# A change to a kernel

A Trainium2 kernel in Tile. Each change is traced through the code before it is run; then its result is given, and at the end why.

## The reference

~~~python
import numpy as np
import jax
import jax.numpy as jnp
def _softmax(x, axis=-1):
    return jax.nn.softmax(x, axis=axis)
def _gelu(x):
    return jax.nn.gelu(x, approximate=True)
def _silu(x):
    return jax.nn.silu(x)
def _sigmoid(x):
    return jax.nn.sigmoid(x)
def _layernorm(x, axis=-1, eps=1e-05):
    m = jnp.mean(x, axis=axis, keepdims=True)
    v = jnp.var(x, axis=axis, keepdims=True)
    return (x - m) / jnp.sqrt(v + eps)
def _scatter_add(tgt, idx, src, axis=0):
    return tgt.at[idx].add(src)
def _segment_sum(src, seg, n):
    return jax.ops.segment_sum(src, seg, n)
kernel_name = 'mk_adaln_d1_jaxref_r4_99c1df'
def setup_inputs(seed: int=0):
    np.random.seed(seed)
    _w = jnp.asarray
    def _L0_attn_setup():
        import jax, jax.numpy as jnp
        import numpy as np
        INPUT_SIZE = 256
        STATE_SIZE = 256
        OUTPUT_SIZE = 256
        key = jax.random.key(seed)
        ks = jax.random.split(key, 8)
        B, T = (8, 512)
        u = jax.random.normal(ks[0], (B, T, INPUT_SIZE), dtype=jnp.float32)
        log_A = jax.random.normal(ks[1], (STATE_SIZE,), dtype=jnp.float32) * 0.5
        sB = 1.0 / np.sqrt(INPUT_SIZE)
        sC = 1.0 / np.sqrt(STATE_SIZE)
        sD = 1.0 / np.sqrt(INPUT_SIZE)
        W_B = jax.random.uniform(ks[2], (STATE_SIZE, INPUT_SIZE), jnp.float32, -sB, sB)
        b_B = jax.random.uniform(ks[3], (STATE_SIZE,), jnp.float32, -sB, sB)
        W_C = jax.random.uniform(ks[4], (OUTPUT_SIZE, STATE_SIZE), jnp.float32, -sC, sC)
        b_C = jax.random.uniform(ks[5], (OUTPUT_SIZE,), jnp.float32, -sC, sC)
        W_D = jax.random.uniform(ks[6], (OUTPUT_SIZE, INPUT_SIZE), jnp.float32, -sD, sD)
        b_D = jax.random.uniform(ks[7], (OUTPUT_SIZE,), jnp.float32, -sD, sD)
        log_dt = jnp.full((1,), -1.0, dtype=jnp.float32)
        return {'u': u, 'log_A': log_A, 'W_B': W_B, 'b_B': b_B, 'W_C': W_C, 'b_C': b_C, 'W_D': W_D, 'b_D': b_D, 'log_dt': log_dt}
    _L0_attn_in = _L0_attn_setup()
    def _L0_ffn_setup():
        import jax, jax.numpy as jnp
        import numpy as np
        import math
        BETA = 0.9
        THRESHOLD = 1.0
        NUM_STEPS = 5
        ALPHA = 2.0
        @jax.custom_vjp
        def spike_fn(u):
            return (u > 0).astype(u.dtype)
        def _spike_fwd(u):
            return (spike_fn(u), u)
        def _spike_bwd(u, g):
            s = jnp.pi / 2.0 * ALPHA * u
            return (g * (ALPHA / 2.0) / (1.0 + s * s),)
        spike_fn.defvjp(_spike_fwd, _spike_bwd)
        key = jax.random.key(seed)
        k1, k2, k3 = jax.random.split(key, 3)
        n_embd = 256
        x = jax.random.normal(k1, (4, 512, n_embd), dtype=jnp.float32)
        W_fc = jax.random.normal(k2, (4 * n_embd, n_embd), dtype=jnp.float32) / math.sqrt(n_embd)
        W_proj = jax.random.normal(k3, (n_embd, 4 * n_embd), dtype=jnp.float32) / math.sqrt(4 * n_embd)
        return {'x': x, 'W_fc': W_fc, 'W_proj': W_proj}
    _L0_ffn_in = _L0_ffn_setup()
    _L0_c = _w((lambda *s: np.random.randn(*s).astype(np.float32) * 0.05)(16, 256))
    _L0_wmod = _w((lambda *s: np.random.randn(*s).astype(np.float32) * 0.05)(256, 6 * 256) * 256 ** (-0.5))
    _d = {'L0_attn_u': _L0_attn_in['u'], 'L0_attn_log_A': _L0_attn_in['log_A'], 'L0_attn_W_B': _L0_attn_in['W_B'], 'L0_attn_b_B': _L0_attn_in['b_B'], 'L0_attn_W_C': _L0_attn_in['W_C'], 'L0_attn_b_C': _L0_attn_in['b_C'], 'L0_attn_W_D': _L0_attn_in['W_D'], 'L0_attn_b_D': _L0_attn_in['b_D'], 'L0_attn_log_dt': _L0_attn_in['log_dt'], 'L0_ffn_W_fc': _L0_ffn_in['W_fc'], 'L0_ffn_W_proj': _L0_ffn_in['W_proj'], 'L0_c': _L0_c, 'L0_wmod': _L0_wmod}
    _x0 = _d['L0_attn_u']
    _d['L0_attn_u'] = jax.random.normal(jax.random.fold_in(jax.random.key(seed), 1), (16, 1024, 256), dtype=_x0.dtype)
    del _x0
    return _d
def reference(L0_attn_u, L0_attn_log_A, L0_attn_W_B, L0_attn_b_B, L0_attn_W_C, L0_attn_b_C, L0_attn_W_D, L0_attn_b_D, L0_attn_log_dt, L0_ffn_W_fc, L0_ffn_W_proj, L0_c, L0_wmod):
    def _L0_attn_ref(u, log_A, W_B, b_B, W_C, b_C, W_D, b_D, log_dt):
        import jax, jax.numpy as jnp
        import numpy as np
        INPUT_SIZE = 256
        STATE_SIZE = 256
        OUTPUT_SIZE = 256
        dt = jnp.exp(log_dt)
        A = -jnp.exp(log_A)
        A_bar = jnp.exp(A * dt)
        Bu = (jnp.einsum('bti,ni->btn', u, W_B) + b_B) * dt
        Bu_t = jnp.swapaxes(Bu, 0, 1)
        def step(x, bu):
            x = A_bar * x + bu
            return (x, x)
        x0 = jnp.zeros((u.shape[0], A_bar.shape[0]), dtype=u.dtype)
        _, xs = jax.lax.scan(step, x0, Bu_t)
        xs = jnp.swapaxes(xs, 0, 1)
        y = jnp.einsum('btn,on->bto', xs, W_C) + b_C + jnp.einsum('bti,oi->bto', u, W_D) + b_D
        return y
    def _L0_ffn_ref(x, W_fc, W_proj):
        import jax, jax.numpy as jnp
        import numpy as np
        import math
        BETA = 0.9
        THRESHOLD = 1.0
        NUM_STEPS = 5
        ALPHA = 2.0
        @jax.custom_vjp
        def spike_fn(u):
            return (u > 0).astype(u.dtype)
        def _spike_fwd(u):
            return (spike_fn(u), u)
        def _spike_bwd(u, g):
            s = jnp.pi / 2.0 * ALPHA * u
            return (g * (ALPHA / 2.0) / (1.0 + s * s),)
        spike_fn.defvjp(_spike_fwd, _spike_bwd)
        h = jnp.square(jax.nn.relu(jnp.einsum('bsd,fd->bsf', x, W_fc)))
        y = jnp.einsum('bsf,df->bsd', h, W_proj)
        def step(mem, _):
            reset = jax.lax.stop_gradient(spike_fn(mem - THRESHOLD))
            mem_new = BETA * mem + y - reset * THRESHOLD
            spk = spike_fn(mem_new - THRESHOLD)
            return (mem_new, spk)
        mem0 = jnp.zeros_like(y)
        _, spks = jax.lax.scan(step, mem0, None, length=NUM_STEPS)
        return jnp.sum(spks, axis=0) / NUM_STEPS
    x = L0_attn_u
    mod = (_silu(L0_c) @ L0_wmod).reshape(L0_c.shape[0], 6, 1, -1)
    sa, ca, ga, sb, cb, gb = (mod[:, 0], mod[:, 1], mod[:, 2], mod[:, 3], mod[:, 4], mod[:, 5])
    ga = (2 * (ga >= 0) - 1) * jnp.maximum(jnp.abs(ga), 0.25)
    gb = (2 * (gb >= 0) - 1) * jnp.maximum(jnp.abs(gb), 0.25)
    h = _layernorm(x, axis=-1) * (1 + ca) + sa
    x = x + ga * _L0_attn_ref(h, L0_attn_log_A, L0_attn_W_B, L0_attn_b_B, L0_attn_W_C, L0_attn_b_C, L0_attn_W_D, L0_attn_b_D, L0_attn_log_dt)
    h = _layernorm(x, axis=-1) * (1 + cb) + sb
    x = x + gb * _L0_ffn_ref(h, L0_ffn_W_fc, L0_ffn_W_proj)
    return x
_drawn_inputs = setup_inputs
def setup_inputs(seed=0):
    import zlib
    import numpy as np
    out = dict(_drawn_inputs(seed))
    spreads = {}
    factors = {'L0_attn_log_A': 3.858, 'L0_attn_b_B': 6.731, 'L0_attn_b_C': 5.537, 'L0_attn_b_D': 5.578}
    for name, (base, spread) in spreads.items():
        noise = np.random.default_rng([zlib.crc32(name.encode()), seed]).standard_normal(out[name].shape)
        drawn = base * np.exp(spread * noise) if base else spread * noise
        out[name] = jnp.asarray(drawn.astype(out[name].dtype))
    for name, factor in factors.items():
        out[name] = (out[name] * factor).astype(out[name].dtype)
    return out
~~~

## The kernel

This version passes the check below.

~~~python
from contextlib import ExitStack
import numpy as np
import concourse.bass as bass
import concourse.tile as tile
from concourse import mybir
from concourse._compat import with_exitstack
from concourse.masks import make_identity
F32 = mybir.dt.float32
F32R = mybir.dt.float32r
AF = mybir.ActivationFunctionType
ALU = mybir.AluOpType
PSUM = bass.MemoryType.PSUM
P = 128
D = 256
KD = D // P
FF = 1024
KF = FF // P
NB = 16
T = 1024
TT = 512
SUB = TT // P
TILES = NB * T // TT
EPS = 1e-5
HIDB = 4
OB = 3
BETA, THRESHOLD, STEPS = 0.9, 1.0, 5
def spikes(y):
    one, mem, count = np.float32(THRESHOLD), np.float32(0), 0
    for _ in range(STEPS):
        reset = np.float32(mem - one > 0)
        mem = np.float32(np.float32(np.float32(BETA) * mem) + y) - reset * one
        count += int(mem - one > 0)
    return count
def spike_levels():
    levels = []
    for k in range(1, STEPS + 1):
        lo, hi = 0, int(np.float32(4.0).view(np.int32))
        while hi - lo > 1:
            mid = (lo + hi) // 2
            if spikes(np.int32(mid).view(np.float32)) < k:
                lo = mid
            else:
                hi = mid
        levels.append(float(np.int32(lo).view(np.float32)))
    return levels
class InOrder:
    def __init__(self, tc, engine):
        self.tc, self.engine = tc, engine
    def __getattr__(self, name):
        issue = getattr(self.engine, name)
        def issue_in_order(*args, **kwargs):
            return self.tc.keep_in_program_order(issue(*args, **kwargs))
        return issue_in_order
@with_exitstack
def adaln_kernel(ctx: ExitStack, tc: tile.TileContext, x, xq, w_bT, w_cT, w_dT, b_CD, w_fcT, w_projT,
                 cols, wmod, out):
    nc = tc.nc
    V, S, PE, G, Q = (InOrder(tc, e) for e in (nc.vector, nc.scalar, nc.tensor, nc.gpsimd, nc.sync))
    levels = spike_levels()
    const = ctx.enter_context(tc.tile_pool(name="const", bufs=1))
    dram = ctx.enter_context(tc.tile_pool(name="dram", bufs=1, space=bass.MemoryType.DRAM))
    io = ctx.enter_context(tc.tile_pool(name="io", bufs=2))
    work = ctx.enter_context(tc.tile_pool(name="work", bufs=2))
    small = ctx.enter_context(tc.tile_pool(name="small", bufs=4))
    ps_f = ctx.enter_context(tc.tile_pool(name="ps_f", bufs=4, space=PSUM))
    ps_y = ctx.enter_context(tc.tile_pool(name="ps_y", bufs=2, space=PSUM))
    ps_p = ctx.enter_context(tc.tile_pool(name="ps_p", bufs=2, space=PSUM))
    def split(hi, lo, src, E=V):
        S.activation(hi, src, AF.Copy)
        E.tensor_tensor(lo, src, hi.bitcast(F32), ALU.subtract)
    xts, xqs, bcs, gbs = {}, {}, {}, {}
    def load(t):
        if t >= TILES:
            return
        xts[t] = io.tile([P, SUB, D], F32, tag="x", name=f"x_{t}", bufs=3)
        Q.dma_start(out=xts[t], in_=x[t])
    def load_q(t):
        if t >= TILES:
            return
        xqs[t] = io.tile([P, SUB, D], F32, tag="xq", name=f"xq_{t}", bufs=2)
        Q.dma_start(out=xqs[t], in_=xq[t])
    col = const.tile([P, KD * NB + 2 * KD + 1], F32, name="col")
    Q.dma_start(out=col, in_=cols)
    cs = col[:, 0:KD * NB].rearrange("p (k b) -> p k b", k=KD)
    la = col[:, KD * NB:KD * NB + KD]
    bb = col[:, KD * NB + KD:KD * NB + 2 * KD]
    ldt = col[:, KD * NB + 2 * KD:]
    wm1 = work.tile([P, KD, 3 * D], F32, tag="hid", name="wm1", bufs=HIDB)
    wm2 = work.tile([P, KD, 3 * D], F32, tag="hid", name="wm2", bufs=HIDB)
    wm_v = wmod.rearrange("(k p) n -> p k n", p=P)
    load(0)
    Q.dma_start(out=wm1[:, :, 0:D], in_=wm_v[:, :, 0:D])
    fb, fcm, fd = (work.tile([P, KD, D], F32, tag="relu", name=n, bufs=3) for n in ("fb", "fc", "fd"))
    Q.dma_start(out=fb, in_=w_bT.rearrange("(k p) n -> p k n", p=P))
    Q.dma_start(out=wm1[:, :, D:2 * D], in_=wm_v[:, :, D:2 * D])
    Q.dma_start(out=fd, in_=w_dT.rearrange("(k p) n -> p k n", p=P))
    Q.dma_start(out=wm1[:, :, 2 * D:], in_=wm_v[:, :, 2 * D:3 * D])
    spare = work.tile([NB, 8, D], F32, tag="hid", name="spare", bufs=HIDB)
    bcd, rows = spare[0:2, 0], spare[:, 2:5]
    Q.dma_start(out=fcm, in_=w_cT.rearrange("(k p) n -> p k n", p=P))
    Q.dma_start(out=bcd, in_=b_CD.rearrange("(n d) -> n d", n=2))
    load(1)
    Q.dma_start(out=wm2, in_=wm_v[:, :, 3 * D:])
    ff = work.tile([P, KD, FF], F32, tag="hid", name="ff", bufs=HIDB)
    Q.dma_start(out=ff, in_=w_fcT.rearrange("(k p) n -> p k n", p=P))
    load_q(2)
    load(2)
    load_q(3)
    ident = const.tile([P, P], F32, name="ident")
    make_identity(nc, ident)
    first = const.tile([NB, P], F32, name="first")
    G.memset(first, 0.0)
    G.memset(first[0:1], 1.0)
    ones = const.tile([2, NB], F32, name="ones")
    G.memset(ones, 1.0)
    wb = const.tile([P, 2, KD, D], F32R, name="wb")
    wc = const.tile([P, 2, KD, D], F32R, name="wc")
    wd = const.tile([P, 2, KD, D], F32R, name="wd")
    wf = const.tile([P, 2, KD, FF], F32R, name="wf")
    wp = const.tile([P, 2, KF, D], F32R, name="wp")
    bias_b = const.tile([P, KD, NB], F32, name="bias_b")
    bias_f = const.tile([P, KF, NB], F32, name="bias_f")
    s1 = const.tile([P, KD, NB], F32, name="s1")
    s2 = const.tile([P, KD, NB], F32, name="s2")
    sa = const.tile([P, KD, NB], F32, name="sa")
    sb = const.tile([P, KD, NB], F32, name="sb")
    sil = const.tile([P, KD, NB], F32, name="sil")
    edt = const.tile([P, 1], F32, name="edt")
    ea = const.tile([P, KD], F32, name="ea")
    z = const.tile([P, KD], F32, name="z")
    abar = const.tile([P, KD], F32, name="abar")
    rows_a = dram.tile([NB, 2 * D], F32, name="rows_a")
    rows_g = dram.tile([NB, D], F32, name="rows_g")
    def silu_c():
        S.activation(sil, cs, AF.Exp, scale=-1.0)
        S.activation(edt, ldt, AF.Exp)
        S.activation(ea, la, AF.Exp)
        V.tensor_scalar(sil, sil, 1.0, None, ALU.add)
        V.reciprocal(sil, sil)
        V.tensor_tensor(sil, sil, cs, ALU.mult)
    def decay_steps():
        yield V.tensor_scalar(z, ea, edt, -1.0, ALU.mult, ALU.mult)
        yield V.tensor_scalar(z, z, -104.0, 1.0 / 256, ALU.max, ALU.mult)
        factor, r = 1.0, z
        for n in range(9, 1, -1):
            factor *= n
            yield V.scalar_tensor_tensor(abar, r, factor, z, ALU.add, ALU.mult)
            r = abar
        yield V.tensor_scalar(abar, abar, 1.0 / factor, None, ALU.mult)
        for _ in range(8):
            yield V.scalar_tensor_tensor(abar, abar, 2.0, abar, ALU.add, ALU.mult)
        yield V.tensor_scalar(abar, abar, 1.0, None, ALU.add)
    steps = decay_steps()
    def decay(n):
        for _ in range(n):
            next(steps, None)
    def columns(wm, which, name):
        ps = ps_f.tile([P, KD, NB], F32, tag="ps_f", name=f"ps_{name}")
        for m in range(KD):
            at = which * D + m * P
            for k in range(KD):
                PE.matmul(ps[:, m], lhsT=wm[:, k, at:at + P], rhs=sil[:, k], start=k == 0, stop=k == KD - 1)
        return ps
    def gate(wm, name):
        ps = ps_f.tile([NB, D], F32, tag="ps_f", name=f"ps_{name}")
        for k in range(KD):
            PE.matmul(ps, lhsT=sil[:, k], rhs=wm[:, k, 2 * D:], start=k == 0, stop=k == KD - 1)
        return ps
    def gate_rows(ps, row, factor):
        up = spare[:, 6]
        S.activation(up, ps, AF.Abs)
        V.tensor_scalar(up, up, 0.25, factor, ALU.max, ALU.mult)
        V.tensor_scalar(row, ps, 0.0, 2.0, ALU.is_ge, ALU.mult)
        V.scalar_tensor_tensor(row, row, -1.0, up, ALU.add, ALU.mult)
    def load_rows(b):
        bc = io.tile([P, 2, D], F32, tag="bc", name=f"bc_{b}", bufs=2)
        Q.dma_start(
            out=bc.rearrange("p n d -> p (n d)"),
            in_=rows_a[b:b + 1, :].rearrange("o e -> (o e)").partition_broadcast(P),
        )
        bcs[b] = bc
    def load_gb(b):
        gb = io.tile([P, 1, D], F32, tag="gb", name=f"gb_{b}", bufs=2)
        Q.dma_start(
            out=gb[:, 0],
            in_=rows_g[b:b + 1, :].rearrange("o e -> (o e)").partition_broadcast(P),
        )
        gbs[b] = gb
    PASSES = ((0, 0), (1, 0), (0, 1))
    def products(ps, w, v, first, last, stationary_w, passes=PASSES, shared=False):
        for n, (i, j) in enumerate(passes):
            for k in range(2):
                a, c = w(i, k), v(j, k)
                PE.matmul(ps, lhsT=a if stationary_w else c, rhs=c if stationary_w else a,
                          start=first and n == 0 and k == 0, stop=last and n == len(passes) - 1 and k == 1,
                          skip_group_check=shared)
    norms = {}
    class Norm:
        pass
    def moments(key, src, between=lambda: None, blocks=range(SUB)):
        if key not in norms:
            n = norms[key] = Norm()
            n.sts = [small.tile([P, 6], F32, tag=f"st{s}{key[0]}", name=f"st_{key}_{s}", bufs=2)
                     for s in range(SUB)]
        for s in blocks:
            V.bn_stats(norms[key].sts[s], src[:, s])
            between()
    def aggregate(key):
        n = norms[key]
        n.mv = small.tile([P, SUB, 2], F32, tag="mv", name=f"mv_{key}")
        for s in range(SUB):
            V.bn_aggr(n.mv[:, s], n.sts[s])
    def root_in(key, E):
        n = norms[key]
        n.v = small.tile([P, SUB], F32, tag="v", name=f"v_{key}")
        n.m = small.tile([P, SUB], F32, tag="m", name=f"m_{key}")
        E.tensor_scalar(n.v, n.mv[:, :, 1], EPS, 1.0, ALU.add, ALU.mult)
        E.tensor_scalar(n.m, n.mv[:, :, 0], -1.0, 1.0, ALU.mult, ALU.mult)
    def root(key):
        n = norms[key]
        n.q = small.tile([P, SUB], F32, tag="q", name=f"q_{key}")
        S.activation(n.q, n.v, AF.Sqrt)
    def root_inverse(key):
        q = norms[key].q
        V.reciprocal(q, q)
    def newton(key, E, between=lambda: None):
        n = norms[key]
        n.e = small.tile([P, SUB], F32, tag="e", name=f"e_{key}")
        n.r = small.tile([P, SUB], F32, tag="r", name=f"r_{key}")
        E.tensor_tensor(n.e, n.q, n.q, ALU.mult)
        between()
        E.tensor_tensor(n.e, n.e, n.v, ALU.mult)
        between()
        E.tensor_scalar(n.e, n.e, -0.5, 1.5, ALU.mult, ALU.add)
        between()
        E.tensor_tensor(n.r, n.q, n.e, ALU.mult)
        between()
        E.tensor_tensor(n.m, n.m, n.r, ALU.mult)
    def normalise(key, src):
        n = norms.pop(key)
        xn = work.tile([P, SUB, D], F32, tag="xn", name=f"xn_{key}", bufs=3)
        for s in range(SUB):
            S.activation(xn[:, s], src[:, s], AF.Identity, bias=n.m[:, s:s + 1], scale=n.r[:, s:s + 1])
        xns[key] = xn
    def normalise_by(key, src, engines):
        n = norms.pop(key)
        xn = work.tile([P, SUB, D], F32, tag="xn", name=f"xn_{key}", bufs=3)
        for s, E in enumerate(engines):
            if E is S:
                S.activation(xn[:, s], src[:, s], AF.Identity, bias=n.m[:, s:s + 1], scale=n.r[:, s:s + 1])
            else:
                E.tensor_scalar(xn[:, s], src[:, s], n.r[:, s:s + 1], n.m[:, s:s + 1], ALU.mult, ALU.add)
        xns[key] = xn
    def hop(key):
        w = work.tile([P, D // 32, SUB, 32], F32, tag="xn", name=f"w_{key}", bufs=3)
        V.transpose(w.rearrange("p j s u -> p s j u"),
                    xns.pop(key).rearrange("p s (j r) -> p s j r", r=32))
        d = dram.tile([D, TT], F32, tag=f"hop_{key[0]}", name=f"hop_{key}", bufs=2)
        dv = d.rearrange("(j r) (q c) -> q r j c", r=32, q=P // 32)
        for q in range(P // 32):
            Q.dma_start(out=dv[q], in_=w[32 * q:32 * q + 32].rearrange("r j s u -> r j (s u)"))
        v = work.tile([P, KD, TT], F32, tag="turned", name=f"v_{key}", bufs=3)
        Q.dma_start(out=v, in_=d.rearrange("(k p) t -> p k t", p=P))
        vs[key] = v
    def scale_of(key):
        t = int(key[1:])
        return (s1 if key[0] == "a" else s2)[:, :, t // 2:t // 2 + 1]
    def scaled_hi(key, src):
        hs[key] = work.tile([P, 2, KD, TT], F32R, tag="h", name=f"h_{key}", bufs=3)
        scale = scale_of(key)
        for k in range(KD):
            S.activation(hs[key][:, 0, k], src(k), AF.Identity, scale=scale[:, k])
    def scaled_lo(key, src):
        h, scale = hs[key], scale_of(key)
        for k in range(KD):
            V.scalar_tensor_tensor(h[:, 1, k], src(k), scale[:, k], h[:, 0, k].bitcast(F32),
                                   ALU.mult, ALU.subtract)
    def turned_hi(key):
        scaled_hi(key, lambda k: vs[key][:, k])
    def turned_lo(key):
        scaled_lo(key, lambda k: vs[key][:, k])
        vs.pop(key)
    pts = {}
    def transpose(key, pool=ps_f, tag="ps_f"):
        xn = xns.pop(key)
        for k in range(KD):
            ps = pts[key, k] = pool.tile([P, TT], F32, tag=tag, name=f"pt_{key}_{k}")
            for s in range(SUB):
                PE.transpose(ps[:, s * P:(s + 1) * P], xn[:, s, k * P:(k + 1) * P], ident)
    ys, vs, xns, hs, xbs, xss, xsps, x1s, relus, hids, accs, outs = ({} for _ in range(12))
    def residual(t, half, E=G):
        b = t // 2
        xt = xbs[t] = xts[t]
        xt = xt[:, 2 * half:2 * half + 2]
        E.tensor_tensor(xt, xt, bcs[b][:, 1:2].to_broadcast([P, 2, D]), ALU.add)
    pbs = {}
    def state_input(t):
        h = hs[f"a{t}"]
        for m in range(KD):
            ps = pbs[t, m] = ps_f.tile([P, TT], F32, tag="ps_f", name=f"pb_{t}_{m}")
            products(ps, lambda i, k: wb[:, i, k, m * P:(m + 1) * P], lambda j, k: h[:, j, k], True, True, True)
    bus = {}
    def state_bias(t, blocks=range(KD)):
        b = t // 2
        for m in blocks:
            bu = bus[t, m] = work.tile([P, TT], F32, tag="bu", name=f"bu_{t}_{m}")
            S.activation(bu, pbs.pop((t, m)), AF.Identity, bias=bias_b[:, m, b:b + 1])
    def state_scan(t, blocks=range(KD)):
        if t not in xss:
            xss[t] = work.tile([P, KD, TT], F32, tag="xs", name=f"xs_{t}")
        for m in blocks:
            V.tensor_tensor_scan(xss[t][:, m], abar[:, m:m + 1].to_broadcast([P, TT]), bus.pop((t, m)),
                                 xss[t - 1][:, m, TT - 1:TT] if t % 2 else 0.0, ALU.mult, ALU.add)
    def state_hi(t, blocks=slice(0, KD)):
        if t not in xsps:
            xsps[t] = work.tile([P, 2, KD, TT], F32R, tag="xsp", name=f"xsp_{t}", bufs=1)
        S.activation(xsps[t][:, 0, blocks], xss[t][:, blocks], AF.Copy)
    def state_lo(t, blocks=slice(0, KD)):
        V.tensor_tensor(xsps[t][:, 1, blocks], xss[t][:, blocks], xsps[t][:, 0, blocks].bitcast(F32),
                        ALU.subtract)
    def mix_part(t, g, w, a, first, last):
        for late in range(2):
            for j in range(2):
                cols = slice((2 * g + j) * P, (2 * g + j + 1) * P)
                products(ys[t, g][:, j], lambda i, k: w[:, i, k], lambda i, k: a[:, i, k, cols],
                         first and j == 0 and not late, last and late == 1, False,
                         PASSES[2:] if late else PASSES[:2], True)
    def mix_h(t, g):
        if g == 0:
            x1s[t] = work.tile([P, SUB, D], F32, tag="x1", name=f"x1_{t}", bufs=4)
        ys[t, g] = ps_y.tile([P, 2, D], F32, tag="ps_y", name=f"py_{t}_{g}")
        mix_part(t, g, wd, hs[f"a{t}"], True, False)
    def mix_xs(t, g):
        mix_part(t, g, wc, xsps[t], False, True)
    def mix_out(t, g):
        b = t // 2
        dst = x1s[t][:, 2 * g:2 * g + 2]
        V.tensor_tensor(dst, ys.pop((t, g)), bcs[b][:, 0:1].to_broadcast([P, 2, D]), ALU.mult)
        V.tensor_tensor(dst, dst, xbs[t][:, 2 * g:2 * g + 2], ALU.add)
    def expand_begin(t, pair):
        b, h2 = t // 2, hs[f"b{t}"]
        a = relus[t, pair] = work.tile([P, 2, TT], F32, tag="relu", name=f"a_{t}_{pair}", bufs=3)
        ps = [ps_f.tile([P, TT], F32, tag="ps_f", name=f"pf_{t}_{2 * pair + j}") for j in range(2)]
        for j in range(2):
            m = 2 * pair + j
            products(ps[j], lambda i, k: wf[:, i, k, m * P:(m + 1) * P], lambda i, k: h2[:, i, k], True, True, True)
        def rest(part):
            if part == 0:
                for j in range(2):
                    src, dst = ps[j], a[:, j]
                    if t:
                        src = src.rearrange("p (q s u) -> p s q u", q=P // 32, s=SUB)
                        dst = dst.rearrange("p (s q u) -> p s q u", q=P // 32, s=SUB)
                    S.activation(dst, src, AF.Relu, bias=bias_f[:, 2 * pair + j, b:b + 1])
                S.activation(a, a, AF.Square)
            else:
                hid = hids[t, pair] = work.tile([P, 2, 2, TT], F32R, tag="hid", name=f"hid_{t}_{pair}", bufs=HIDB)
                S.activation(hid[:, 0], a, AF.Copy)
        return rest
    def expand(t, pair):
        rest = expand_begin(t, pair)
        rest(0)
        rest(1)
    def hidden_lo(t, pair):
        hid = hids[t, pair]
        V.tensor_tensor(hid[:, 1], relus.pop((t, pair)), hid[:, 0].bitcast(F32), ALU.subtract)
    def contract_part(acc, hid, pair, block, first, passes=PASSES):
        at = slice(block * P, (block + 1) * P)
        products(acc, lambda i, k: wp[:, i, 2 * pair + k], lambda i, k: hid[:, i, k, at],
                 first and pair == 0, pair == KF // 2 - 1 and passes[-1] == PASSES[-1], False, passes, True)
    def contract(t, pair):
        for passes in (PASSES[:2], PASSES[2:]):
            for g in range(SUB // 2):
                if (t, g) not in accs:
                    accs[t, g] = ps_p.tile([P, 2, D], F32, tag="ps_p", name=f"pp_{t}_{g}")
                for j in range(2):
                    contract_part(accs[t, g][:, j], hids[t, pair], pair, 2 * g + j, j == 0 and len(passes) == 2,
                                  passes)
    def spike(t, ps, s):
        n = ps.shape[1]
        o = outs[t, s] = work.tile([P, n, D], F32, tag="o", name=f"o_{t}_{s}", bufs=OB)
        V.tensor_scalar(o, ps, levels[0], None, ALU.is_gt)
        for level in levels[1:]:
            V.scalar_tensor_tensor(o, ps, level, o, ALU.is_gt, ALU.add)
    def output(t, s, E):
        b = t // 2
        o = outs.pop((t, s))
        n = o.shape[1]
        E.tensor_tensor(o, o, gbs[b].to_broadcast([P, n, D]), ALU.mult)
        E.tensor_tensor(o, o, x1s[t][:, s:s + n], ALU.add)
        Q.dma_start(out=out[t, :, s:s + n], in_=o)
    def last_tile(t):
        b, h2 = t // 2, hs[f"b{t}"]
        half = TT // 2
        hid = [work.tile([P, 2, 2, TT], F32R, tag="hid", name=f"hid_{t}_{pair}", bufs=HIDB)
               for pair in range(KF // 2)]
        def expand_half(g, pair):
            a = work.tile([P, 2, half], F32, tag="relu", name=f"a_{t}_{pair}_{g}", bufs=3)
            for j in range(2):
                m = 2 * pair + j
                ps = ps_f.tile([P, half], F32, tag="ps_f", name=f"pf_{t}_{m}_{g}")
                products(ps, lambda i, k: wf[:, i, k, m * P:(m + 1) * P],
                         lambda i, k: h2[:, i, k].rearrange("p (q s u) -> p s q u", q=P // 32, s=SUB)
                         [:, 2 * g:2 * g + 2], True, True, True)
                S.activation(a[:, j], ps, AF.Relu, bias=bias_f[:, m, b:b + 1])
            S.activation(a, a, AF.Square)
            at = slice(g * half, (g + 1) * half)
            split(hid[pair][:, 0, :, at], hid[pair][:, 1, :, at], a)
        acc = ps_p.tile([P, 2, D], F32, tag="ps_p", name=f"pp_{t}_0")
        for pair in range(KF // 2):
            expand_half(0, pair)
        for pair in range(KF // 2):
            expand_half(1, pair)
            for s in range(2):
                contract_part(acc[:, s], hid[pair], pair, s, s == 0)
        spike(t, acc, 0)
        output(t, 0, G)
        late = {}
        for s, pool, tag in ((2, ps_p, "ps_p"), (3, ps_y, "ps_y")):
            late[s] = pool.tile([P, 1, D], F32, tag=tag, name=f"pp_{t}_{s}")
        for s, pairs in ((2, (0, 1, 2)), (3, (0, 1)), (2, (3,)), (3, (2, 3))):
            for pair in pairs:
                contract_part(late[s][:, 0], hid[pair], pair, s, True)
            if 3 in pairs:
                spike(t, late[s], s)
                output(t, s, G if s == 2 else V)
    def halves(w, wt, n, at):
        S.activation(w[:, 0, n, at], wt[:, n, at], AF.Copy)
    def halves_lo(w, wt, n, at, E):
        E.tensor_tensor(w[:, 1, n, at], wt[:, n, at], w[:, 0, n, at].bitcast(F32), ALU.subtract)
    def fc(pair):
        return slice(None), slice(2 * pair * P, (2 * pair + 2) * P)
    def proj(pair):
        return slice(2 * pair, 2 * pair + 2), slice(None)
    zero = work.tile([P, TT], F32, tag="turned", name="zero", bufs=3)
    V.memset(zero, 0.0)
    ps_zero = ps_y.tile([P, TT], F32, tag="ps_y", name="ps_zero")
    def run_idle(n):
        PE.matmul(ps_zero[:, 0:n], lhsT=zero[:, 0:P], rhs=zero[:, 0:n], start=True, stop=True)
    for _ in range(2):
        run_idle(TT)
    silu_c()
    S.activation(sa[:, 0, 0:1], edt, AF.Sqrt)
    ps_sa = columns(wm1, 0, "sa")
    decay(6)
    moments("a0", xts[0], between=lambda: decay(1))
    aggregate("a0")
    root_in("a0", V)
    root("a0")
    S.activation(sa, ps_sa, AF.Copy)
    decay(1)
    ps_ca = columns(wm1, 1, "ca")
    ps_bb = ps_p.tile([P, KD, NB], F32, tag="ps_p", name="ps_bb")
    for m in range(KD):
        for k in range(KD):
            PE.matmul(ps_bb[:, m], lhsT=fb[:, k, m * P:(m + 1) * P], rhs=sa[:, k],
                      start=k == 0, stop=k == KD - 1)
    S.activation(wb[:, 0], fb, AF.Identity, scale=edt)
    S.activation(wd[:, 0], fd, AF.Copy)
    root_inverse("a0")
    newton("a0", V, lambda: decay(1))
    normalise_by("a0", xts[0], (V, S, V, S))
    V.tensor_scalar(s1, ps_ca, 1.0, None, ALU.add)
    V.scalar_tensor_tensor(wb[:, 1], fb, edt, wb[:, 0].bitcast(F32), ALU.mult, ALU.subtract)
    transpose("a0")
    decay(2)
    for m in range(KD):
        V.tensor_scalar(bias_b[:, m], ps_bb[:, m], bb[:, m:m + 1], edt, ALU.add, ALU.mult)
    decay(8)
    scaled_hi("a0", lambda k: pts["a0", k])
    ps_ga = gate(wm1, "ga")
    scaled_lo("a0", lambda k: pts["a0", k])
    V.tensor_tensor(wd[:, 1], fd, wd[:, 0].bitcast(F32), ALU.subtract)
    gate_rows(ps_ga, rows[:, 0], 1.0)
    S.activation(wc[:, 0], fcm, AF.Copy)
    state_input(0)
    ps_bd = ps_p.tile([NB, D], F32, tag="ps_p", name="ps_bd")
    PE.matmul(ps_bd, lhsT=ones, rhs=bcd, start=True, stop=False)
    for k in range(KD):
        PE.matmul(ps_bd, lhsT=sa[:, k], rhs=fd[:, k], start=False, stop=k == KD - 1)
    state_bias(0)
    state_scan(0, (0,))
    V.tensor_tensor(rows[:, 1], ps_bd, rows[:, 0], ALU.mult)
    Q.dma_start(out=rows_a, in_=rows[:, 0:2].rearrange("b n d -> b (n d)"))
    load_rows(1)
    mix_h(0, 0)
    ps_bc = ps_p.tile([P, 2, D], F32, tag="ps_p", name="ps_bc")
    PE.matmul(ps_bc.rearrange("p n d -> p (n d)"), lhsT=first, rhs=rows[:, 0:2].rearrange("b n d -> b (n d)"),
              start=True, stop=True)
    mix_h(0, 1)
    state_hi(0, slice(0, 1))
    state_scan(0, (1,))
    state_lo(0, slice(0, 1))
    V.tensor_tensor(wc[:, 1], fcm, wc[:, 0].bitcast(F32), ALU.subtract)
    state_hi(0, slice(1, 2))
    bcs[0] = io.tile([P, 2, D], F32, tag="bc", name="bc_0", bufs=2)
    S.activation(bcs[0], ps_bc, AF.Copy)
    state_lo(0, slice(1, 2))
    for half in range(2):
        residual(0, half, V)
    mix_xs(0, 0)
    mix_out(0, 0)
    moments("b0", x1s[0], blocks=(0, 1))
    mix_xs(0, 1)
    mix_out(0, 1)
    ps_cb = columns(wm2, 1, "cb")
    ps_sb = columns(wm2, 0, "sb")
    S.activation(sb, ps_sb, AF.Copy)
    moments("b0", x1s[0], blocks=(2, 3))
    aggregate("b0")
    root_in("b0", V)
    root("b0")
    halves(wf, ff, *fc(0))
    moments("a1", xts[1], blocks=(0, 1))
    root_inverse("b0")
    newton("b0", V)
    V.tensor_scalar(s2, ps_cb, 1.0, None, ALU.add)
    normalise_by("b0", x1s[0], (V, S, V, S))
    halves_lo(wf, ff, *fc(0), V)
    ps_gb = gate(wm2, "gb")
    ps_bf = ps_p.tile([P, KF, NB], F32, tag="ps_p", name="ps_bf")
    def shift_f(*blocks):
        for m in blocks:
            for k in range(KD):
                PE.matmul(ps_bf[:, m], lhsT=ff[:, k, m * P:(m + 1) * P], rhs=sb[:, k],
                          start=k == 0, stop=k == KD - 1)
    shift_f(0, 1, 2, 3, 4)
    transpose("b0")
    shift_f(5, 6, 7)
    halves(wf, ff, *fc(1))
    halves_lo(wf, ff, *fc(1), G)
    moments("a1", xts[1], blocks=(2, 3))
    aggregate("a1")
    root_in("a1", V)
    scaled_hi("b0", lambda k: pts["b0", k])
    scaled_lo("b0", lambda k: pts["b0", k])
    root("a1")
    V.tensor_copy(bias_f, ps_bf)
    root_inverse("a1")
    newton("a1", V)
    normalise_by("a1", xts[1], (V, S, V, S))
    fp = work.tile([P, KF, D], F32, tag="hid", name="fp", bufs=HIDB)
    Q.dma_start(out=fp, in_=w_projT.rearrange("(k p) n -> p k n", p=P))
    load(3)
    gate_rows(ps_gb, rows[:, 2], 1.0 / STEPS)
    Q.dma_start(out=rows_g, in_=rows[:, 2])
    def first_period():
        load_gb(0)
        r0 = expand_begin(0, 0)
        r0(0)
        halves(wf, ff, *fc(2))
        halves_lo(wf, ff, *fc(2), G)
        moments("a2", xqs[2])
        aggregate("a2")
        root_in("a2", V)
        r1 = expand_begin(0, 1)
        root("a2")
        transpose("a1", ps_p, "ps_p")
        r2 = expand_begin(0, 2)
        root_inverse("a2")
        newton("a2", G)
        scaled_hi("a1", lambda k: pts["a1", k])
        scaled_lo("a1", lambda k: pts["a1", k])
        r0(1)
        for half in range(2):
            residual(1, half)
        hidden_lo(0, 0)
        normalise("a2", xqs[2])
        hop("a2")
        load_q(4)
        halves(wp, fp, *proj(0))
        halves_lo(wp, fp, *proj(0), G)
        state_input(1)
        r1(0)
        state_bias(1)
        state_scan(1)
        for g in range(2):
            mix_h(1, g)
        r1(1)
        hidden_lo(0, 1)
        state_hi(1)
        state_lo(1)
        contract(0, 0)
        r2(0)
        halves(wp, fp, *proj(1))
        halves_lo(wp, fp, *proj(1), G)
        halves(wf, ff, *fc(3))
        halves_lo(wf, ff, *fc(3), G)
        moments("a3", xqs[3])
        aggregate("a3")
        root_in("a3", V)
        root("a3")
        root_inverse("a3")
        newton("a3", G)
        r2(1)
        for g in range(2):
            mix_xs(1, g)
        turned_hi("a2")
        hidden_lo(0, 2)
        for g in range(2):
            mix_out(1, g)
        turned_lo("a2")
        contract(0, 1)
        normalise("a3", xqs[3])
        hop("a3")
        load_q(5)
        moments("b1", x1s[1])
        aggregate("b1")
        root_in("b1", V)
        root("b1")
        root_inverse("b1")
        newton("b1", G)
        for half in range(2):
            residual(2, half)
        state_input(2)
        state_bias(2)
        state_scan(2)
        for g in range(2):
            mix_h(2, g)
        normalise("b1", x1s[1])
        state_hi(2)
        state_lo(2)
        hop("b1")
        load(4)
        load_rows(2)
        for pair in (2, 3):
            halves(wp, fp, *proj(pair))
            halves_lo(wp, fp, *proj(pair), G)
        r3 = expand_begin(0, 3)
        moments("a4", xqs[4])
        aggregate("a4")
        root_in("a4", V)
        root("a4")
        root_inverse("a4")
        newton("a4", G)
        r3(0)
        turned_hi("a3")
        r3(1)
        turned_lo("a3")
        hidden_lo(0, 3)
        contract(0, 2)
        for g in range(2):
            mix_xs(2, g)
            mix_out(2, g)
        normalise("a4", xqs[4])
        hop("a4")
        moments("b2", x1s[2])
        aggregate("b2")
        root_in("b2", V)
        root("b2")
        root_inverse("b2")
        newton("b2", G)
        turned_hi("b1")
        turned_lo("b1")
        state_input(3)
        state_bias(3)
        for half in range(2):
            residual(3, half)
        state_scan(3)
        state_hi(3)
        state_lo(3)
        contract(0, 3)
        normalise("b2", x1s[2])
        for g in range(2):
            mix_h(3, g)
    def period(t):
        one, two, three, four = (t + n < TILES for n in range(1, 5))
        b2, a3, a4 = f"b{t + 2}", f"a{t + 3}", f"a{t + 4}"
        if t % 2 == 0:
            load_gb(t // 2)
            if four:
                load_rows((t + 4) // 2)
        spike(t - 1, accs.pop((t - 1, 0)), 0)
        if one:
            hop(f"b{t + 1}")
        expand(t, 0)
        output(t - 1, 0, G)
        spike(t - 1, accs.pop((t - 1, 1)), 2)
        output(t - 1, 2, G)
        expand(t, 1)
        hidden_lo(t, 0)
        if four:
            moments(a4, xqs[t + 4])
        hidden_lo(t, 1)
        if three:
            turned_hi(a3)
        if two:
            mix_xs(t + 2, 0)
            mix_out(t + 2, 0)
            mix_xs(t + 2, 1)
            mix_out(t + 2, 1)
        load(t + 4)
        load_q(t + 5)
        expand(t, 2)
        if four:
            aggregate(a4)
            root_in(a4, G)
        if three:
            for half in range(2):
                residual(t + 3, half)
            turned_lo(a3)
        contract(t, 0)
        if two:
            moments(b2, x1s[t + 2])
        if four:
            root(a4)
        if one:
            turned_hi(f"b{t + 1}")
        if four:
            root_inverse(a4)
        if two:
            aggregate(b2)
            root_in(b2, G)
        if four:
            newton(a4, G)
        hidden_lo(t, 2)
        contract(t, 1)
        if one:
            turned_lo(f"b{t + 1}")
        expand(t, 3)
        if two:
            root(b2)
        hidden_lo(t, 3)
        if two:
            root_inverse(b2)
            newton(b2, G)
        if three:
            state_input(t + 3)
            state_bias(t + 3)
            state_scan(t + 3)
        if four:
            normalise(a4, xqs[t + 4])
            hop(a4)
        contract(t, 2)
        if three:
            state_hi(t + 3)
            state_lo(t + 3)
            for g in range(2):
                mix_h(t + 3, g)
        if two:
            normalise(b2, x1s[t + 2])
        contract(t, 3)
    first_period()
    for t in range(1, TILES - 1):
        period(t)
    t = TILES - 2
    for g in range(2):
        spike(t, accs.pop((t, g)), 2 * g)
        output(t, 2 * g, G)
    last_tile(TILES - 1)
_INS = ["x", "xq", "w_bT", "w_cT", "w_dT", "b_CD", "w_fcT", "w_projT", "cols", "wmod"]
def kernel(L0_attn_u, L0_attn_log_A, L0_attn_W_B, L0_attn_b_B, L0_attn_W_C, L0_attn_b_C, L0_attn_W_D,
           L0_attn_b_D, L0_attn_log_dt, L0_ffn_W_fc, L0_ffn_W_proj, L0_c, L0_wmod):
    import concourse.bacc as bacc
    from concourse.bass_utils import run_bass_kernel_spmd
    def rows(v):
        v = np.asarray(v)
        return v.reshape(KD, P, -1).transpose(1, 0, 2).reshape(P, -1)
    laid = {
        "x": np.asarray(L0_attn_u).reshape(TILES, SUB, P, D).transpose(0, 2, 1, 3),
        "xq": np.asarray(L0_attn_u).reshape(TILES, P // 32, SUB, 32, D).transpose(0, 1, 3, 2, 4).reshape(TILES, P, SUB, D),
        "w_bT": np.asarray(L0_attn_W_B).T, "w_cT": np.asarray(L0_attn_W_C).T,
        "w_dT": np.asarray(L0_attn_W_D).T,
        "b_CD": np.concatenate([np.asarray(L0_attn_b_C), np.asarray(L0_attn_b_D)]),
        "w_fcT": np.asarray(L0_ffn_W_fc).T, "w_projT": np.asarray(L0_ffn_W_proj).T,
        "cols": np.concatenate([rows(np.asarray(L0_c).T), rows(L0_attn_log_A), rows(L0_attn_b_B),
                                np.broadcast_to(np.asarray(L0_attn_log_dt), (P, 1))], axis=1),
        "wmod": L0_wmod,
    }
    nc = bacc.Bacc("TRN2", target_bir_lowering=False, num_devices=1)
    arrays, args = {}, []
    for name in _INS:
        a = np.ascontiguousarray(laid[name])
        arrays[f"in_{name}"] = a
        args.append(nc.dram_tensor(f"in_{name}", a.shape, mybir.dt.from_np(a.dtype), kind="ExternalInput").ap())
    out = nc.dram_tensor("out_0", (TILES, P, SUB, D), F32, kind="ExternalOutput").ap()
    with tile.TileContext(nc) as tc:
        adaln_kernel(tc, *args, out)
    r = run_bass_kernel_spmd(nc, [arrays], core_ids=[0])
    laid_out = np.asarray(r.results[0]["out_0"]).reshape(TILES, P, SUB, D)
    return laid_out.transpose(0, 2, 1, 3).reshape(NB, T, D)
~~~

## The check

Each version is built for the chip and then run in the instruction-level simulator with its race detector on. The run must end, and the outputs must be finite and agree with the reference within bounds. A version can fail by a data race, a semaphore race, a deadlock, NaN or inf, wrong values, a read of memory that it has not written, or a refusal by the build. The simulator fills memory that was never written with NaN and refuses most reads of bytes that still belong to an earlier tile. Tile gives a tile its slot at its first write; tiles of one tag take their slots in the order in which the code first writes them, while other ready work may be reordered; a deadlock over slots is found when the kernel is built.

## Change 1, to the kernel above

~~~diff
--- before.py
+++ after.py
@@ -524,141 +524,141 @@
             for k in range(KD):
                 PE.matmul(ps_bf[:, m], lhsT=ff[:, k, m * P:(m + 1) * P], rhs=sb[:, k],
                           start=k == 0, stop=k == KD - 1)
-    shift_f(0, 1, 2, 3, 4)
+    shift_f(0, 1, 2, 3, 4, 5, 6)
     transpose("b0")
-    shift_f(5, 6, 7)
+    shift_f(7)
     halves(wf, ff, *fc(1))
     halves_lo(wf, ff, *fc(1), G)
     moments("a1", xts[1], blocks=(2, 3))
+    scaled_hi("b0", lambda k: pts["b0", k])
+    scaled_lo("b0", lambda k: pts["b0", k])
+    V.tensor_copy(bias_f, ps_bf)
     aggregate("a1")
     root_in("a1", V)
-    scaled_hi("b0", lambda k: pts["b0", k])
-    scaled_lo("b0", lambda k: pts["b0", k])
+    halves(wf, ff, *fc(2))
     root("a1")
-    V.tensor_copy(bias_f, ps_bf)
     root_inverse("a1")
     newton("a1", V)
-    normalise_by("a1", xts[1], (V, S, V, S))
     fp = work.tile([P, KF, D], F32, tag="hid", name="fp", bufs=HIDB)
     Q.dma_start(out=fp, in_=w_projT.rearrange("(k p) n -> p k n", p=P))
     load(3)
-    gate_rows(ps_gb, rows[:, 2], 1.0 / STEPS)
-    Q.dma_start(out=rows_g, in_=rows[:, 2])
     def first_period():
         load_gb(0)
         r0 = expand_begin(0, 0)
         r0(0)
-        halves(wf, ff, *fc(2))
+        normalise_by("a1", xts[1], (V, S, V, S))
         halves_lo(wf, ff, *fc(2), G)
+        r0(1)
+        gate_rows(ps_gb, rows[:, 2], 1.0 / STEPS)
+        Q.dma_start(out=rows_g, in_=rows[:, 2])
+        r1 = expand_begin(0, 1)
+        r1(0)
         moments("a2", xqs[2])
+        transpose("a1", ps_p, "ps_p")
+        scaled_hi("a1", lambda k: pts["a1", k])
+        scaled_lo("a1", lambda k: pts["a1", k])
+        r2 = expand_begin(0, 2)
         aggregate("a2")
         root_in("a2", V)
-        r1 = expand_begin(0, 1)
         root("a2")
-        transpose("a1", ps_p, "ps_p")
-        r2 = expand_begin(0, 2)
         root_inverse("a2")
         newton("a2", G)
-        scaled_hi("a1", lambda k: pts["a1", k])
-        scaled_lo("a1", lambda k: pts["a1", k])
-        r0(1)
+        r1(1)
+        hidden_lo(0, 0)
         for half in range(2):
             residual(1, half)
-        hidden_lo(0, 0)
         normalise("a2", xqs[2])
         hop("a2")
         load_q(4)
         halves(wp, fp, *proj(0))
         halves_lo(wp, fp, *proj(0), G)
         state_input(1)
-        r1(0)
         state_bias(1)
         state_scan(1)
         for g in range(2):
             mix_h(1, g)
-        r1(1)
+        r2(0)
         hidden_lo(0, 1)
         state_hi(1)
         state_lo(1)
         contract(0, 0)
-        r2(0)
         halves(wp, fp, *proj(1))
         halves_lo(wp, fp, *proj(1), G)
-        halves(wf, ff, *fc(3))
-        halves_lo(wf, ff, *fc(3), G)
+        r2(1)
         moments("a3", xqs[3])
         aggregate("a3")
         root_in("a3", V)
         root("a3")
         root_inverse("a3")
         newton("a3", G)
-        r2(1)
+        halves(wf, ff, *fc(3))
+        halves_lo(wf, ff, *fc(3), G)
         for g in range(2):
             mix_xs(1, g)
         turned_hi("a2")
         hidden_lo(0, 2)
+        turned_lo("a2")
         for g in range(2):
             mix_out(1, g)
-        turned_lo("a2")
         contract(0, 1)
         normalise("a3", xqs[3])
         hop("a3")
         load_q(5)
         moments("b1", x1s[1])
+        for pair in (2, 3):
+            halves(wp, fp, *proj(pair))
+            halves_lo(wp, fp, *proj(pair), G)
         aggregate("b1")
         root_in("b1", V)
         root("b1")
         root_inverse("b1")
         newton("b1", G)
-        for half in range(2):
-            residual(2, half)
         state_input(2)
         state_bias(2)
         state_scan(2)
+        for half in range(2):
+            residual(2, half)
         for g in range(2):
             mix_h(2, g)
+        state_hi(2)
         normalise("b1", x1s[1])
-        state_hi(2)
         state_lo(2)
         hop("b1")
         load(4)
         load_rows(2)
-        for pair in (2, 3):
-            halves(wp, fp, *proj(pair))
-            halves_lo(wp, fp, *proj(pair), G)
         r3 = expand_begin(0, 3)
+        r3(0)
         moments("a4", xqs[4])
         aggregate("a4")
         root_in("a4", V)
+        r3(1)
         root("a4")
         root_inverse("a4")
         newton("a4", G)
-        r3(0)
         turned_hi("a3")
-        r3(1)
+        hidden_lo(0, 3)
         turned_lo("a3")
-        hidden_lo(0, 3)
         contract(0, 2)
         for g in range(2):
             mix_xs(2, g)
             mix_out(2, g)
         normalise("a4", xqs[4])
         hop("a4")
+        state_input(3)
+        state_bias(3)
+        turned_hi("b1")
+        state_scan(3)
+        turned_lo("b1")
+        state_hi(3)
         moments("b2", x1s[2])
         aggregate("b2")
         root_in("b2", V)
         root("b2")
         root_inverse("b2")
         newton("b2", G)
-        turned_hi("b1")
-        turned_lo("b1")
-        state_input(3)
-        state_bias(3)
+        state_lo(3)
         for half in range(2):
             residual(3, half)
-        state_scan(3)
-        state_hi(3)
-        state_lo(3)
         contract(0, 3)
         normalise("b2", x1s[2])
         for g in range(2):
~~~

### Trace

1. Hunks in order.
- `shift_f` is regrouped around `transpose("b0")`: `ps_bf` and tag `ps_f`.
- `scaled_hi/lo("b0")` and the `bias_f` copy move up; `halves(wf, ff, *fc(2))` moves ahead of `root("a1")`.
- `normalise_by("a1")`, `gate_rows(ps_gb, ...)` and the `rows_g` DMA move into `first_period`: tags `xn`, `ps_f`, `hid` (through `spare`) and DRAM tile `rows_g`.
- `r0`, `r1`, `r2` and `r3` parts shift: tags `relu`, `hid`, `ps_f`.
- `fc(3)`, `proj(2)`, `proj(3)`, the residuals, `turned_*` and the tile-3 state steps move.

2. First two hunks. All eight `ps_bf` blocks are issued on PE before `V.tensor_copy(bias_f, ps_bf)`. `transpose("b0")` reads `xn_b0`, which both normalising engines wrote earlier. Its `pts` entries exist before `scaled_hi("b0")`. Each column block in `ps_bf` finishes its two-matmul group before the next starts, so clearing written bits harms no open group. These moves are sound.

3. Does `ps_f` (4 slots) survive holding `ps_gb` longer? At `expand_begin(0, 0)` the live tiles are gb plus pf_0 and pf_1, since `scaled_lo("b0")` precedes and frees pt_b0. `r0(0)` frees two; `gate_rows` frees gb before `r1`. Then pf_2 and pf_3 are freed by `r1(0)`; pf_4 and pf_5 stay while `state_input(1)` adds two, making 4. `state_bias(1)` frees two, then `r2(0)` the rest. It fits.

4. Can tag `hid` (4 slots) block? Setup fills it with wm1, wm2, spare and ff. `fp` takes a freed wm slot, wm1 or wm2; hid_0_0 at `r0(1)` takes the other, because `gate(wm2, "gb")` is already on PE. hid_0_1 at `r1(1)` needs spare, whose last use is the `rows_g` DMA, issued earlier in the text. hid_0_2 at `r2(1)` follows `contract(0, 0)`, which frees hid_0_0. hid_0_3 at `r3(1)` follows `fc(3)`, `proj(2)` and `proj(3)`, so ff and fp are free. No cycle appears.

5. DRAM tile `rows_g`: who writes it before its first read? Previously `Q.dma_start(out=rows_g, in_=rows[:, 2])` preceded the call of `first_period()`. Now the function begins with `load_gb(0)`, whose DMA has `in_=rows_g[b:b + 1, :]`, b=0. Only later, after `halves_lo(wf, ff, *fc(2), G)` and `r0(1)`, come `gate_rows(ps_gb, rows[:, 2], 1.0 / STEPS)` and the DMA into `rows_g`. The `def` itself executes nothing, so the read is traced first.

6. Could scheduling repair that order? Both DMAs go through `Q`, which is wrapped in `InOrder`, so the issue order is read then write. Dependencies come from access history in traced order: the pair is write-after-read, so the write is held behind the read. No other line writes `rows_g`; it is a `bufs=1` tile with its own name. Thus the read at `load_gb(0)` meets never-written bytes on every schedule.

7. Is gb_0 replaced before use? `period(t)` calls `load_gb(t // 2)` only for even t; t=2 loads gb_1. `output(0, ...)` in period 1 and `output(1, ...)` in period 2 use `gbs[0]`, so batch 0 multiplies spikes by unwritten data, NaN in the simulator. The middle trip t=16 loads b=8 and the last even trip t=30 loads b=15, both after the real write, so only batch 0 suffers. The source read itself comes before any such multiply.

8. Remaining buffers. `relu` has 3 slots: a_0_0..2, and a_0_3 follows `hidden_lo(0, 0)`. `xsp` has one: xsp_2 follows `mix_xs(1, *)`, and xsp_3 follows `mix_xs(2, *)`. `h` has 3: h_b1 is written after `mix_h(2, *)` released h_a2. `ps_p` has 2: pt_a1 follows the `bias_f` copy, and pp_0_* follow `scaled_lo("a1")`. `turned`: v_a2 and v_a3 are consumed before v_b1 is turned. `xn_a1` is complete before `transpose("a1", ps_p, "ps_p")`. `fc(2)` high is written before its low half and before `expand_begin(0, 2)`. Nothing further turns up.

9. Weighing: the moved `rows_g` write now lies behind its first reader, certain on every schedule. NaN in batch 0 would be the downstream symptom, and a refusal by the build for a tile with no writer is a weaker alternative. The forecast is a failure by a read of memory never written.

Verdict before the run: it reads memory that it has not written, or goes out of bounds (chance of passing: 3 in 100).

### Result

The version produced NaN or inf.

~~~text
NonfiniteError: rows_g_133 has 32768 nan elements, 100%
~~~

## Trying a fix

Steps 5 and 6 found it: `load_gb(0)` reads `rows_g` before its only write. The message's `rows_g_133` is that tile; its 32768 NaN elements are one 256-element row broadcast to 128 partitions. The read must follow the moved write, which lets `gate_rows` stay late.

~~~diff
--- before.py
+++ after.py
@@ -544,5 +544,4 @@
     load(3)
     def first_period():
-        load_gb(0)
         r0 = expand_begin(0, 0)
         r0(0)
@@ -552,4 +551,5 @@
         gate_rows(ps_gb, rows[:, 2], 1.0 / STEPS)
         Q.dma_start(out=rows_g, in_=rows[:, 2])
+        load_gb(0)
         r1 = expand_begin(0, 1)
         r1(0)
~~~

The broadcast now has the `rows_g` write as its traced producer, and `gbs[0]` is still set well before `output(0, 0, G)` in `period(1)`. The DMA waits on `Q`, but neither `gate_rows` nor the `rows_g` write needs a later `Q` transfer, and no tile is added. The `ps_f`, `hid`, `relu` and `h` counts still fit. The remaining risk is a slot cycle hidden by the NaN in the long reordered period. Chance of passing: 90 in 100.

The patched version passed the check.

The patched version passed, which confirms the missing producer as the fault and shows no second one behind it; it was not run on a chip. The patch cures the fault with no more order than the data needs. All other moves stay, untested one by one. It gives up only the broadcast's place at the head of `first_period`. The NaN could not have hidden a slot cycle, as the try feared: a deadlock over slots is found when the kernel is built, and the failing version had been built before it ran. The other `load_gb` calls, in `period`, already follow the write, so none needs mending.

## Why change 1 failed

The rule that decides the case is the check's statement that never-written memory holds NaN, together with the traced order: Tile derives dependencies from that order and cannot turn a read followed by a write into a write followed by a read. Before the change, the write stood ahead of the call `first_period()`. A chip would be harmed too (not run): `gbs[0]` would take whatever DRAM held, and `output` would multiply the spikes of tiles 0 and 1 by it.

The trace in hindsight. The trace had the cause: steps 5 and 6 decided it. The verdict's read of unwritten memory was reported as NaN.

Step 9 expects NaN in batch 0 as the downstream symptom, but the check stopped earlier, at the data read from `rows_g`, before any multiply by `gbs[0]`. Its weaker alternative, a refusal by the build, did not occur.

Step 7's trips recount correctly: TILES is 32, the last even trip is 30, and it loads b=15. The failing version got through its build without a deadlock over slots, which already agreed with the slot counts in steps 3, 4 and 8; the patched version keeps those tiles and passed.

To carry over. When a write to a tile is moved, compare its new place with every read of the same bytes in the order in which the code is traced, the opening lines of a called function included. Tile orders accesses to the same bytes as traced and does not put a later write before an earlier read.
